# A change to a kernel

A Trainium2 kernel in raw Bass. Each change is traced through the code before it is run; then its result is given, and at the end why.

## The inputs

From the reference program:

~~~python
kernel_name = 'mk_xattn_ffn_d1_seqx_r4_265d83'
~~~

The reference program's inputs, by name, type and shape:

~~~text
x: float32 [16, 128, 256]
ctx_1024: float32 [16, 128, 256]
L0_xattn_igate_kernel: float32 [768, 8]
L0_xattn_igate_bias: float32 [8]
L0_xattn_fgate_kernel: float32 [768, 8]
L0_xattn_fgate_bias: float32 [8]
L0_ffn_switch_w: float32 [256, 8]
L0_ffn_switch_b: float32 [8]
L0_ffn_w1: float32 [8, 256, 1024]
L0_ffn_b1: float32 [8, 1024]
L0_ffn_w2: float32 [8, 1024, 256]
L0_ffn_b2: float32 [8, 256]
~~~

## The kernel

This version passes the check below. Parts that the changes do not touch are left out, as marked.

~~~python
from contextlib import ExitStack
import concourse.bass as bass
from concourse import mybir
ALU = mybir.AluOpType
ACT = mybir.ActivationFunctionType
AX_X = mybir.AxisListType.X
F32 = mybir.dt.float32
F16 = mybir.dt.float16
BF16 = mybir.dt.bfloat16
I32 = mybir.dt.int32
U32 = mybir.dt.uint32
P = 128
NH = 8
HD = 32
G = P // HD
LN_EPS = 1e-5
MASKED = -1e30
TOKEN_SCALE = 2048.0
GW = 96
ds = bass.ds
def xattn_ffn_kernel(nc, x, ctx_in, ig_w, ig_b, fg_w, fg_b, sw_w, sw_b, w1, b1, w2, b2, out):
    B, S, D = x.shape
    E, _, F = w1.shape
    N = B * S
    KC = D // P
    FC = F // P
    NT = N // P
    TILES = NT + E - 1
    BH = B * NH
    TP = 24
    NOWHERE = 2 * N
    PAIRS = B // 2
    HALF = KC * F
    W1HI, W2HI, W1LO, W2LO = 0, HALF, 2 * HALF, 3 * HALF
    assert S == P and BH == P and KC == 2 and FC * D == HALF and E == PAIRS and E == NH
# ... lines 36 to 39 left out
    transposed_dram = nc.dram_tensor("transposed_dram", (B, P, 2 * D), F32, kind="Internal").ap()
# ... lines 41 to 43 left out
    with ExitStack() as stack:
        def sb(name, shape, dt=F32):
            return stack.enter_context(nc.sbuf_tensor(name, shape, dt))
        def sem(name):
            return stack.enter_context(nc.semaphore(name))
        psum = stack.enter_context(nc.psum_tensor("psum", [P, 8, 512], F32))
        weights = sb("weights", [P, E + 1, 4 * HALF], F16)
        rows = sb("rows", [P, B, D])
        ident = sb("ident", [P, P])
        ident16 = sb("ident16", [P, P], F16)
        identb = sb("identb", [P, P], BF16)
        upto = sb("upto", [P, P])
        before = sb("before", [P, P], BF16)
        ones32 = sb("ones32", [P, P])
        onesb = sb("onesb", [P, P], BF16)
        mask = sb("mask", [P, G, P], BF16)
        gates = sb("gates", [P, 2, BH])
        exp_negmax = sb("exp_negmax", [P, BH])
        logits = sb("logits", [P, B, E])
        gate_bias = sb("gate_bias", [P, 2, NH])
        router_bias = sb("router_bias", [P, E])
        router_w = sb("router_w", [P, KC, GW])
        b1_cols = sb("b1_cols", [P, E * FC])
        square_sums = sb("square_sums", [P, E, 2])
        partial_sums = sb("partial_sums", [P, 2])
        head_norm = sb("head_norm", [P, 2, NH])
        head_rms = sb("head_rms", [P, 2, NH])
        weight_scale = sb("weight_scale", [P, E, 2])
        eps_col = sb("eps_col", [P, 2])
        exponent = sb("exponent", [P, 2], I32)
        tile_expert = sb("tile_expert", [P, 32], I32)
        stat6 = sb("stat6", [P, 2, 6])
        moments = sb("moments", [P, 2, 2])
        WORDS = 9536
        shared = sb("shared", [P, WORDS])
        class Region:
            def __init__(self, at=0):
                self.at = at
            def __call__(self, shape, dt=F32):
# ... lines 83 to 85 left out
                words = n * (2 if dt in (F16, BF16) else 4) // 4
# ... lines 87 to 102 left out
        junk = r([HALF], F16)
# ... lines 104 to 118 left out
        magnitude, decayed, log1p, log_forget, cum, a_rows, run_max, rest, cum_max = (r([P]) for _ in range(9))
        r = Region()
        top, total, prob, position, smallest = (r([B]) for _ in range(5))
        diff, chance, key, onehot, place, totals_et, scan, inside, base_et, spare = (r([BH]) for _ in range(10))
        onehot_b = r([BH], BF16)
        zeros128 = r([P])
        expert_no = r([BH])
        tile_edge = r([P])
        tile_no = r([32, E])
# ... lines 128 to 136 stand in the diff
        spread = shared[:, r.at:r.at + B * 4 * TP // 2].bitcast(F16).rearrange("p (b v s) -> p b v s", b=B, v=4)
        r.at += B * 4 * TP // 2
        chosen = r([4 * TP])
        target_f = r([TP])
        gather_u = sb("gather_u", [P, TP], U32)
        scatter_u = sb("scatter_u", [P, TP], U32)
        probs = sb("probs", [P, TP])
        gather_now = sb("gather_now", [P, 4], U32)
        scatter_now = sb("scatter_now", [P, 4], U32)
        r = Region()
        tok16 = r([2, 2 * D], F16)
        tok_cols = r([2, 2 * KC * P], F16)
        hidden = r([2, FC * P])
        hid16 = r([2, 2 * FC * P], F16)
        y_tile = r([2, D])
        row_ring = r([4, D])
        b2_rows = r([E, D])
        gelu_scale = sb("gelu_scale", [P, E])
        hidden_scale = sb("hidden_scale", [P, E])
# ... lines 156 to 161 stand in the diff
        cum_ps, igt_ps, cmt_ps = psum[:, 5, 0:P], psum[:, 6, 0:P], psum[:, 7, 0:P]
        add_ps = [psum[:, 0, :], psum[:, 1, :]]
        score_ps = [psum[:, 2, :], psum[:, 3, :]]
        head_ps = [psum[:, 4, :], psum[:, 5, :]]
        ncols_ps = psum[:, 6, :]
# ... lines 167 to 173 stand in the diff
        tokc_ps = [psum[:, 4, 0:256].bitcast(F16), psum[:, 5, 0:256].bitcast(F16)]
        y_ps = [psum[:, 6, :], psum[:, 7, :]]
        gate_w_in = sem("gate_w_in")
# ... lines 177 to 179 left out
        b1_ready = sem("b1_ready")
# ... lines 181 to 200 left out
        vec2 = sem("vec2")
# ... lines 202 to 211 left out
        scores_done = sem("scores_done")
# ... lines 213 to 225 left out
        hi_ready = sem("hi_ready")
        lo_ready = sem("lo_ready")
        vec4 = sem("vec4")
# ... lines 229 to 234 stand in the diff
        route_ready = sem("route_ready")
        scales_ready = sem("scales_ready")
        x1_stored = sem("x1_stored")
# ... lines 238 to 254 left out
        def at(first, n):
            return slice(first, first + n) if isinstance(first, int) else ds(first, n)
# ... lines 257 to 266 left out
        def has(n, low, high):
            return not isinstance(n, int) or low <= n < high
        def peeled(eng, body, first, loop_first, loop_last, last):
            for i in range(first, loop_first):
                body(i)
            with eng.Fori(loop_first, loop_last) as i:
                body(i)
            for i in range(loop_last, last):
                body(i)
# ... lines 276 to 284 left out
        def in_fours(eng, body, first, stop, last):
            fours = (stop - first) // 4
            for s in range(first):
                body(s, s % 4)
            with eng.Fori(first // 4, first // 4 + fours) as i:
                for u in range(4):
                    body(4 * i + u, u)
            for s in range(first + 4 * fours, last):
                body(s, s % 4)
        class TileExperts:
# ... lines 295 to 297 left out
            def load(self, s, u):
                self.eng.reg_load(self.regs[u % 4], tile_expert[0:1, at(s, 1)])
                return self.of(u)
            def of(self, u):
                return self.eng.snap(self.regs[u % 4], min_val=0, max_val=E - 1)
# ... lines 303 to 305 left out
        def _(sp):
            def load(landed, source, i, q, target):
                if has(i, 1, PAIRS):
                    sp.wait_ge(landed[q], 16 * i)
                    sp.sem_inc(waited[2], 1)
                sp.dma_start(target, source[at(2 * i + q, 1)].rearrange("a s d -> (a s) d")).then_inc(landed[q], 16)
            def loads(i, m):
                for q in range(2):
                    if has(i, 0, PAIRS - 1):
                        load(x_in, x, i + 1, q, row(2 * (i + 1) + q, 0, D))
                    if has(i, 2, PAIRS):
# ... lines 317 to 323 stand in the diff
                landed, source, n = ((w1_in, w1_v, KC), (w2_in, w2_v, FC))[j]
                if e > 0:
                    sp.wait_ge(landed, 16 * e)
                sp.dma_start(raw(e)[:, HALF * j:HALF * (j + 1)].rearrange("p (n d) -> p n d", n=n),
                             source[e]).then_inc(landed, 16)
            for q in range(2):
                load(x_in, x, 0, q, row(q, 0, D))
            in_twos(sp, loads, 2, PAIRS - 1, PAIRS)
            def qk_loads(i, q):
                b = 2 * i + q
                if has(i, 1, PAIRS):
                    sp.wait_ge(scores_done, KC * (b - 1))
                one = transposed_dram[at(b, 1)].rearrange("a p c -> (a p) c")
                for g in range(G):
                    sp.dma_start(q_diag[HD * g:HD * (g + 1), q, :].rearrange("p (k c) -> p k c", k=KC)[
                                     :, :, P * g:P * (g + 1)],
                                 one[HD * g:HD * (g + 1), 0:D].rearrange("p (k s) -> p k s", k=KC)
                                 ).then_inc(scores_in[q], 16)
                sp.dma_start(k_cols[:, q, :], one[:, D:2 * D]).then_inc(scores_in[q], 16)
# ... lines 343 to 355 left out
            def attention(i):
                early = isinstance(i, int) and i + 3 < E
                if early:
                    weight_load(i + 3, 0)
                if has(i, 1, PAIRS):
                    qk_loads(i, 0)
                    exponent_loads(i, 0)
                if has(i, 2, PAIRS + 1):
                    v_load(i - 1, 1)
                if early:
                    weight_load(i + 3, 1)
                if has(i, 1, PAIRS):
                    qk_loads(i, 1)
                    exponent_loads(i, 1)
                    v_load(i, 0)
                if has(i, 3, PAIRS + 3):
                    x1_store(i - 3)
                if has(i, 4, PAIRS + 4):
                    normed_store(i - 4)
# ... lines 375 to 390 left out
            sp.wait_ge(presets_ready, 1)
            for q in range(2):
                v_load(0, q)
# ... lines 394 to 406 stand in the diff
            attention(0)
            peeled(sp, attention, 1, 5, PAIRS, PAIRS + 4)
            sp.wait_ge(row_in[0], 16)
            sp.dma_start(b2_rows.rearrange("p e d -> p (e d)"),
                         b2.rearrange("e d -> (e d)").partition_broadcast(P)).then_inc(b2_in, 16)
            for q in range(2):
                sp.wait_ge(y_stored[q], 16 * ((TILES + 1 - q) // 2))
        @block.gpsimd
        def _(pool):
            chain = [0]
            def link(ins):
                chain[0] += 1
                ins.then_inc(pool_step, 1)
                pool.wait_ge(pool_step, chain[0])
# ... lines 421 to 423 left out
            nc.gpsimd.memset(ones32[:], 1.0)
# ... lines 425 to 428 left out
            nc.gpsimd.affine_select(out=upto[:], in_=ones32[:], compare_op=ALU.is_ge, fill=0.0, base=0,
# ... lines 430 to 446 left out
            def lo(e, h):
                pool.wait_ge(hi_ready, 2 * e + h + 1)
                if not (isinstance(e, int) and e == 0):
                    pool.wait_ge(lo_ready, 2 * e)
                nc.gpsimd.tensor_tensor(part(e, W1LO + HALF * h, HALF), raw(e)[:, HALF * h:HALF * (h + 1)],
                                        part(e, W1HI + HALF * h, HALF), ALU.subtract).then_inc(lo_ready, 1)
            def residual(j):
                by_head = heads.rearrange("p q (h d) -> p (q h) d", h=NH)
                pool.wait_ge(rms_ready, j + 1)
                nc.gpsimd.tensor_tensor(
                    by_head, by_head,
                    head_rms[:].rearrange("p q h -> p (q h)").unsqueeze(2).broadcast_to([P, 2 * NH, HD]),
                    ALU.mult).then_inc(heads_normed, 1)
                pool.wait_ge(heads_normed, j + 1)
                pool.sem_inc(waited[1], 1)
                two = rows[:, at(2 * j, 2), :]
                nc.gpsimd.tensor_tensor(two, two, heads, ALU.add).then_inc(x1_ready, 1)
            def attention(i):
# ... lines 465 to 473 stand in the diff
            nc.gpsimd.iota(tile_edge, pattern=[[0, E], [P, B]], base=0, channel_multiplier=0,
                           allow_small_or_imprecise_dtypes=True)
            nc.gpsimd.iota(tile_no, pattern=[[1, 32], [0, E]], base=0, channel_multiplier=0,
                           allow_small_or_imprecise_dtypes=True)
            nc.gpsimd.iota(place_no, pattern=[[1, P]], base=0, channel_multiplier=0,
                           allow_small_or_imprecise_dtypes=True)
            nc.gpsimd.iota(slot_no, pattern=[[1, TP]], base=0, channel_multiplier=0,
                           allow_small_or_imprecise_dtypes=True)
            nc.gpsimd.iota(values[:, :, 0], pattern=[[P, B]], base=1, channel_multiplier=1,
# ... lines 483 to 485 left out
            nc.gpsimd.tensor_tensor(spread, in_tile.unsqueeze(2).broadcast_to([P, B, 4, TP]),
                                    values.unsqueeze(3).broadcast_to([P, B, 4, TP]),
                                    ALU.mult).then_inc(spread_ready, 1)
# ... lines 489 to 493 left out
            def move_rows(s, u):
                if has(s, 0, TILES - 4):
# ... lines 496 to 498 left out
                if has(s, 4, TILES + 4):
                    pool.wait_ge(y_ready, s - 3)
                    pool.sem_inc(waited[1], 1)
                    pool.indirect_dma_start(out=out_f, out_offset=bass.IndirectOffsetOnAxis(
                        ap=scatter_now[:, u:u + 1], axis=0), in_=y_tile[:, u % 2, :], in_offset=None,
                        bounds_check=last_token, oob_is_err=False,
                        compute_op=ALU.add).then_inc(y_stored[u % 2], 16)
            pool.wait_ge(normed_stored, 16 * PAIRS)
            pool.wait_ge(x1_stored, 16 * PAIRS)
            pool.wait_ge(route_ready, 1)
            for s in range(4):
                gather(s, s, gather_u[:, s:s + 1])
            in_fours(pool, move_rows, 4, TILES - 4, TILES + 4)
        @block.scalar
        def _(act):
# ... lines 514 to 529 left out
            def columns(i):
                for q in range(2):
                    t = 2 * i + q
                    act.wait_ge(cols_done, t + 1)
                    if not (isinstance(i, int) and i == 0):
# ... lines 535 to 540 left out
            def squares(e, j):
                act.wait_ge((w1_in, w2_in)[j], 16 * (e + 1))
                if j == 0 and has(e, 1, E):
                    act.wait_ge(logits_done, e)
                if j == 1 or not (isinstance(e, int) and e == 0):
                    act.wait_ge(sq_done, 2 * e + j)
                nc.scalar.activation(junk, raw(e)[:, HALF * j:HALF * (j + 1)], ACT.Square,
                                     accum_out=partial_sums[:, j:j + 1]).then_inc(sq_done, 1)
            act.wait_ge(eps_ready, 1)
            norm_pair(0)
            act.dma_start(router_w[:, :, 0:E], sw_w.rearrange("(k p) e -> p k e", p=P)).then_inc(consts_in, 16)
            act.dma_start(b1_rows[0:E * FC, :], b1.rearrange("e (c p) -> (e c) p", p=P)).then_inc(consts_in, 16)
            act.dma_start(router_bias[:], sw_b.partition_broadcast(P)).then_inc(consts_in, 16)
# ... lines 554 to 565 stand in the diff
                for k in range(KC):
                    act.wait_ge(add_done, KC * b + k + 1)
                    if k == 0 and not (isinstance(b, int) and b < 2):
# ... lines 569 to 571 left out
            def hi(e, h):
                act.wait_ge(scaled, 2 * e + h + 1)
                if h == 0 and not (isinstance(e, int) and e == 0):
# ... lines 575 to 577 left out
            def attention(i):
                if has(i, 0, PAIRS):
                    decays(2 * i, 0)
                if has(i, 1, E + 1):
                    hi(i - 1, 0)
                if has(i, 4, PAIRS + 4):
                    act.wait_ge(ncols_done, i - 3)
                    if has(i, 5, PAIRS + 4):
                        act.wait_ge(logits_done, i)
                    nc.scalar.activation(normed_cols, ncols_ps, ACT.Copy).then_inc(ncols_ready, 1)
                if has(i, 0, E - 1):
                    squares(i + 1, 0)
                if has(i, 0, PAIRS):
                    decays(2 * i + 1, 1)
                if has(i, 1, E + 1):
                    hi(i - 1, 1)
                if has(i, 0, E - 1):
                    squares(i + 1, 1)
                if has(i, 1, PAIRS + 1):
                    act.wait_ge(rms_sums, i)
                    nc.scalar.activation(head_rms[:], head_rms[:], ACT.Ln, scale=1.0 / HD,
                                         bias=eps_col[:, 1:2]).then_inc(rms_ln_done, 1)
                    act.wait_ge(rms_ln_done, i)
                    nc.scalar.activation(head_rms[:], head_rms[:], ACT.Exp, scale=-0.5).then_inc(rms_ready, 1)
                if has(i, 2, PAIRS + 2):
                    rstd(i - 2 + PAIRS)
            peeled(act, attention, 0, 5, PAIRS - 1, PAIRS + 4)
            act.wait_ge(diff_ready, 1)
            nc.scalar.activation(chance, diff, ACT.Exp).then_inc(chance_ready, 1)
            experts = TileExperts(act)
            def gelu(s, q):
                e = experts.load(s, q)
                for c in range(FC):
                    if c % 4 == 0:
                        act.wait_ge(hidden_done[c // 4], s + 1)
                        if not (isinstance(s, int) and s < 2):
                            act.wait_ge(hid_ready[c // 4], s - 1)
                    ins = nc.scalar.activation(
                        hidden[:, q, P * c:P * (c + 1)], hidden_ps[q][c // 4][:, P * (c % 4):P * (c % 4 + 1)],
                        ACT.Gelu_apprx_tanh, bias=b1_cols[:, ds(e * FC + c, 1)], scale=gelu_scale[:, ds(e, 1)])
                    if c % 4 == 3:
                        ins.then_inc(gelu_ready[c // 4], 1)
            act.wait_ge(scales_ready, 1)
            in_fours(act, lambda s, u: gelu(s, u % 2), 4, TILES, TILES)
        @block.tensor
        def _(pe):
            pe.wait_ge(ident_ready, 1)
            def turn(i, m, q):
                t = 2 * i + q
# ... lines 627 to 637 left out
            def gate(i, q):
                t = 2 * i + q
                pe.wait_ge(cols_ready, t + 1)
                if not (isinstance(t, int) and t < 2):
# ... lines 642 to 646 left out
            def gates_pair(i, m):
# ... lines 648 to 651 left out
                if has(i, 0, 1) and isinstance(i, int):
# ... lines 653 to 657 left out
            nc.tensor.transpose(b1_ps[:, 0:E * FC], b1_rows[0:E * FC, :],
                                ident[0:E * FC, 0:E * FC]).then_inc(b1_done, 1)
            pe.wait_ge(presets_ready, 1)
            pe.wait_ge(log_forget_ready, 1)
            nc.tensor.matmul(cum_ps, log_forget, upto[:], start=True, stop=True)
# ... lines 663 to 668 stand in the diff
                                        start=True, stop=True)
            def scores(i, q):
                b = 2 * i + q
                pe.wait_ge(scores_in[q], 16 * SCORE_DMAS * (i + 1))
                for k in range(KC):
                    if not (isinstance(b, int) and b == 0):
# ... lines 675 to 680 left out
                for k in range(KC):
                    if not (isinstance(b, int) and b == 0):
# ... lines 683 to 686 left out
            def values(i, q):
# ... lines 688 to 690 left out
                if not (isinstance(b, int) and b < 2):
# ... lines 692 to 699 left out
            def attention(i):
                if has(i, 0, E) or has(i, 5, PAIRS + 5):
                    if has(i, 1, PAIRS + 5):
                        pe.wait_ge(logits_read, i)
                    else:
                        pe.wait_ge(exp_negmax_ready, 1)
                if has(i, 5, PAIRS + 5):
                    pe.wait_ge(ncols_ready, i - 4)
                    for q in range(2):
                        for k in range(KC):
                            last = nc.tensor.matmul(
                                logit_ps[:, GW * q:GW * (q + 1)],
                                normed_cols[:, D * q + P * k:D * q + P * (k + 1)],
                                router_w[:, k, :], start=(k == 0), stop=(k == KC - 1))
                if has(i, 0, E):
                    last = sums(i)
                if has(i, 0, E) or has(i, 5, PAIRS + 5):
                    last.then_inc(logits_done, 1)
                if has(i, 4, PAIRS + 4):
                    pe.wait_ge(normed_ready, i - 3)
                    if has(i, 5, PAIRS + 4):
                        pe.wait_ge(ncols_ready, i - 4)
                    for q in range(2):
                        for k in range(KC):
                            last = nc.tensor.transpose(ncols_ps[:, D * q + P * k:D * q + P * (k + 1)],
                                                       normed[:, q, P * k:P * (k + 1)], ident[:])
                    last.then_inc(ncols_done, 1)
                if has(i, 0, PAIRS):
                    scores(i, 0)
                if has(i, 1, PAIRS + 1):
                    values(i - 1, 1)
                if has(i, 0, PAIRS):
                    scores(i, 1)
                    values(i, 0)
            peeled(pe, attention, 0, 5, PAIRS, PAIRS + 5)
# ... lines 735 to 742 stand in the diff
                for b in range(B // 2 * h, B // 2 * (h + 1)):
                    last = nc.tensor.matmul(chosen_ps, at_place[:, b, :], spread[:, b, :, :].rearrange("p v s -> p (v s)"),
                                            start=(b == 0), stop=(b == B - 1))
            last.then_inc(chosen_done, 1)
            pe.wait_ge(route_ready, 1)
            pe.wait_ge(lo_ready, 2 * E)
            def turn_tokens(s, q):
                pe.wait_ge(tok_ready, s + 1)
                if not (isinstance(s, int) and s < 2):
# ... lines 752 to 757 left out
            def up(s, q, e, c):
                if c == 0:
                    pe.wait_ge(tokc_ready, s + 1)
                    if not (isinstance(s, int) and s < 2):
# ... lines 762 to 773 left out
            def down(s, q, e, c):
                if c == 0 and not (isinstance(s, int) and s < 2):
# ... lines 776 to 779 left out
                for j, out_, w in ((0, y_ps[q], both[:, 1::2, D * c:D * (c + 1)]),
                                   (1, y_ps[q][:, 0:D], both[:, 1, D * c:D * (c + 1)]))[::-1 if c == FC - 1 else 1]:
                    last = nc.tensor.matmul(out_, hid16[:, q, FC * P * j + P * c:FC * P * j + P * (c + 1)], w,
                                            start=(c == 0 and j == 0), stop=(c == FC - 1 and j == 0))
                if c % 4 == 3:
                    last.then_inc(down_done[c // 4], 1)
            experts = TileExperts(pe)
# ... lines 787 to 793 stand in the diff
                    if has(s, 0, TILES):
# ... lines 795 to 804 stand in the diff
            def link(sem_, ins):
                steps[sem_.name] = steps.get(sem_.name, 0) + 1
                ins.then_inc(sem_, 1)
                dve.wait_ge(sem_, steps[sem_.name])
            nc.vector.memset(router_w[:, :, E:], 0.0)
            nc.vector.memset(gate_w[:, :, 2 * NH:], 0.0)
            def gate_weights():
# ... lines 812 to 814 left out
                nc.vector.tensor_tensor(gate_w[:, KC:2 * KC, 0:2 * NH],
                                        gate_raw[:, 1, :].rearrange("p (k h) -> p k h", k=KC),
                                        gate_raw[:, 2, :].rearrange("p (k h) -> p k h", k=KC),
                                        ALU.add).then_inc(gate_w_ready, 1)
            def read_gates(i):
                for q in range(2):
                    t = 2 * i + q
                    dve.wait_ge(gates_done, t + 1)
                    nc.vector.tensor_tensor(gates[:, :, at(NH * t, NH)],
                                            gates_ps[q][:, 0:2 * NH].rearrange("p (j h) -> p j h", j=2),
                                            gate_bias[:], ALU.add).then_inc(gates_read, 1)
            def norm_pair(i):
                if has(i, 1, PAIRS + 1):
                    dve.wait_ge(rstd_ready, i)
                    for q in range(2):
# ... lines 830 to 832 left out
                        nc.vector.tensor_scalar(xn_tile[:, q, :], row(t, 0, D), moments[:, q, 0:1],
                                                moments[:, q, 1:2], ALU.subtract, ALU.mult).then_inc(xn_ready, 1)
# ... lines 835 to 854 left out
            peeled(dve, norm_pair, 2, 2, PAIRS, PAIRS + 2)
            dve.wait_ge(gates_read, B)
            nc.vector.scalar_tensor_tensor(magnitude, gates[:, 1, :], -1.0, gates[:, 1, :], ALU.mult,
# ... lines 858 to 862 left out
            link(vec2, nc.vector.tensor_copy(cum, cum_ps))
            link(vec2, nc.vector.tensor_tensor(a_rows, igt_ps, cum, ALU.subtract))
            link(vec2, nc.vector.tensor_tensor_scan(run_max, a_rows, a_rows, -3.0e38, ALU.max, ALU.max))
            nc.vector.tensor_tensor(cum_max, cum, run_max, ALU.add).then_inc(cum_max_ready, 1)
            for parts, source, sign, ready in ((neg_parts, run_max, -1.0, neg_ready), (a_parts, a_rows, 1.0, a_ready)):
                link(vec2, nc.vector.tensor_scalar(parts[:, 0, :], source, sign, None, ALU.mult))
                link(vec2, nc.vector.scalar_tensor_tensor(rest, source, sign, parts[:, 0, :],
                                                          ALU.mult, ALU.subtract))
# ... lines 871 to 876 stand in the diff
                for k in range(KC):
                    dve.wait_ge(decay_ready, KC * b + k + 1)
                    dve.wait_ge(scores_done, KC * b + k + 1)
                    half = decay[:, q, G * P * k:G * P * (k + 1)]
                    nc.vector.scalar_tensor_tensor(half, score_ps[k], HD ** -0.5, half, ALU.mult,
                                                   ALU.mult).then_inc(product_ready, 1)
            def after_heads(j):
# ... lines 884 to 888 left out
                def divide():
                    dve.wait_ge(heads_done, 2 * j + 2)
                    for sign in (-1.0, 1.0):
                        for q in range(2):
                            sums = head_ps[q][:, ROW_SUM:ROW_SUM + 2 * NH:2]
                            other = exp_negmax[:, at(NH * (2 * j + q), NH)] if sign < 0 else head_norm[:, q, :]
                            ins = nc.vector.scalar_tensor_tensor(head_norm[:, q, :], sums, sign, other,
                                                                 ALU.mult, ALU.max)
                        chain(ins)
                    chain(nc.vector.tensor_scalar(head_norm[:], head_norm[:], 1e-6, None, ALU.add))
                    chain(nc.vector.reciprocal(head_norm[:], head_norm[:]))
                    if not (isinstance(j, int) and j == 0):
                        dve.wait_ge(x1_ready, j)
                    for q in range(2):
                        ins = nc.vector.tensor_tensor(
                            heads[:, q, :].rearrange("p (h d) -> p h d", h=NH),
                            head_ps[q][:, 0:D].rearrange("p (h d) -> p h d", h=NH),
                            head_norm[:, q, :].unsqueeze(2).broadcast_to([P, NH, HD]), ALU.mult)
                    ins.then_inc(heads_scaled, 1)
                def sum_squares():
                    dve.wait_ge(heads_scaled, j + 1)
                    both = heads.rearrange("p q d -> p (q d)")
                    chain(nc.vector.tensor_tensor(squared, both, both, ALU.mult))
                    nc.vector.tensor_reduce(head_rms[:].rearrange("p q h -> p (q h)"),
                                            squared.rearrange("p (h d) -> p h d", d=HD), AX_X,
                                            ALU.add).then_inc(rms_sums, 1)
                return divide, sum_squares
            def stats_x1(j):
                if not (isinstance(j, int) and j == 0):
# ... lines 918 to 929 left out
            def norm_x1(j):
                dve.wait_ge(rstd_ready, PAIRS + j + 1)
                if not (isinstance(j, int) and j == 0):
                    dve.wait_ge(ncols_done, j)
                    dve.wait_ge(normed_stored, 16 * j)
                for q in range(2):
                    ins = nc.vector.tensor_scalar(normed[:, q, :], row(2 * j + q, 0, D), moments[:, q, 0:1],
                                                  moments[:, q, 1:2], ALU.subtract, ALU.mult)
                ins.then_inc(normed_ready, 1)
            def attention(i):
                if has(i, 0, PAIRS):
                    products(2 * i, 0)
                divide = sum_squares = lambda: None
                if has(i, 1, PAIRS + 1):
                    divide, sum_squares = after_heads(i - 1)
                if has(i, 3, PAIRS + 3):
                    norm_x1(i - 3)
                if has(i, 2, PAIRS + 2):
                    stats_x1(i - 2)
                if has(i, 0, E) or has(i, 5, PAIRS + 5):
                    dve.wait_ge(logits_done, i + 1)
                if has(i, 5, PAIRS + 5):
                    ins = nc.vector.tensor_tensor(
                        logits[:, at(2 * (i - 5), 2), :],
                        logit_ps[:, 0:2 * GW].rearrange("p (q e) -> p q e", q=2)[:, :, 0:E],
                        router_bias[:].unsqueeze(1).broadcast_to([P, 2, E]), ALU.add)
                if has(i, 0, E):
                    nc.vector.tensor_copy(square_sums[:, at(i, 1), :].rearrange("p a j -> p (a j)"),
                                          logit_ps[:, SUMS:SUMS + 2])
                    ins = nc.vector.tensor_scalar(exponent[:], logit_ps[:, SUMS:SUMS + 2].bitcast(I32), 24, None,
                                                  ALU.logical_shift_right)
                if has(i, 0, E) or has(i, 5, PAIRS + 5):
                    ins.then_inc(logits_read, 1)
                if has(i, 0, E):
                    dve.wait_ge(logits_read, i + 1)
                    scale = weight_scale[:, at(i, 1), :].rearrange("p a j -> p (a j)")
                    nc.vector.tensor_scalar(scale.bitcast(I32), exponent[:], -float(1 << 23), float(204 << 23),
                                            ALU.mult, ALU.add).then_inc(scale_ready, 1)
                divide()
                if has(i, 0, PAIRS):
                    products(2 * i + 1, 1)
                sum_squares()
                if has(i, 0, E):
                    dve.wait_ge(scale_ready, i + 1)
# ... lines 974 to 980 stand in the diff
            link(vec4, nc.vector.tensor_reduce(top, logits[:], AX_X, ALU.max))
            nc.vector.tensor_tensor(by_tile(diff), logits[:], wide(top), ALU.subtract).then_inc(diff_ready, 1)
            dve.wait_ge(diff_ready, 1)
            dve.wait_ge(numbers_ready, 1)
            link(vec4, nc.vector.tensor_scalar(key, diff, 0.0, float(E), ALU.is_lt, ALU.mult))
            link(vec4, nc.vector.tensor_tensor(key, key, expert_no, ALU.add))
            link(vec4, nc.vector.tensor_reduce(smallest, by_tile(key), AX_X, ALU.min))
# ... lines 988 to 990 left out
            link(vec4, nc.vector.tensor_reduce(total, by_tile(chance), AX_X, ALU.add))
            link(vec4, nc.vector.reciprocal(prob, total))
            link(vec4, nc.vector.tensor_copy(values[:, :, 1], prob))
# ... lines 994 to 1017 stand in the diff
            nc.vector.memset(zeros128, 0.0)
            link(vec4, nc.vector.tensor_copy(by_expert(totals_et), by_tile(total_ps).rearrange("p b e -> p e b")))
            link(vec4, nc.vector.tensor_tensor_scan(scan, totals_et, zeros128, 0.0, ALU.add, ALU.add))
            link(vec4, nc.vector.tensor_tensor(inside, scan, totals_et, ALU.subtract))
            link(vec4, nc.vector.tensor_tensor(counts, by_expert(scan)[:, :, B - 1], by_expert(inside)[:, :, 0],
                                               ALU.subtract))
            link(vec4, nc.vector.tensor_tensor(by_expert(spare), by_expert(tile_edge), wide_e(counts), ALU.is_lt))
            link(vec4, nc.vector.tensor_reduce(run_tiles, by_expert(spare), AX_X, ALU.add))
            link(vec4, nc.vector.tensor_tensor_scan(run_end, run_tiles, zeros128[:, 0:E], 0.0, ALU.add, ALU.add))
            link(vec4, nc.vector.tensor_tensor(run_start, run_end, run_tiles, ALU.subtract))
            link(vec4, nc.vector.tensor_scalar(run_start, run_start, float(P), None, ALU.mult))
            link(vec4, nc.vector.tensor_tensor(run_start, run_start, by_expert(inside)[:, :, 0], ALU.subtract))
            link(vec4, nc.vector.tensor_tensor(by_expert(base_et), by_expert(inside), wide_e(run_start), ALU.add))
            link(vec4, nc.vector.tensor_tensor(by_tile(place), by_tile(rank_ps),
                                               by_expert(base_et).rearrange("p e b -> p b e"), ALU.add))
            link(vec4, nc.vector.tensor_tensor(place, place, onehot, ALU.mult))
            link(vec4, nc.vector.tensor_reduce(position, by_tile(place), AX_X, ALU.add))
# ... lines 1035 to 1049 stand in the diff
            link(vec4, nc.vector.tensor_reduce(tile_expert_f, slot_cmp, AX_X, ALU.add))
            nc.vector.tensor_scalar(tile_expert[:], tile_expert_f, float(E - 1), None, ALU.min)
            dve.wait_ge(chosen_done, 1)
            link(vec4, nc.vector.tensor_copy(chosen, chosen_ps))
            number = chosen[:, 0:TP]
            nc.vector.tensor_scalar(gather_u[:], number, -1.0, 0.0, ALU.add, ALU.max).then_inc(route_ready, 1)
            link(vec4, nc.vector.tensor_scalar(target_f, number, 0.5, float(NOWHERE), ALU.is_lt, ALU.mult))
            link(vec4, nc.vector.scalar_tensor_tensor(target_f, number, -1.0, target_f, ALU.add, ALU.add))
# ... lines 1058 to 1064 stand in the diff
                q = u % 2
                dve.wait_ge(row_in[u], 4 * (s - u) + 16)
                if not (isinstance(s, int) and s < 2):
                    dve.wait_ge(tokc_done, s - 1)
                nc.vector.tensor_scalar(tok16[:, q, 0:D], row_ring[:, u, :], TOKEN_SCALE, None,
                                        ALU.mult).then_inc(tok_step, 1)
                if has(s, 0, TILES - 4):
                    nc.vector.tensor_copy(gather_now[:, u:u + 1], gather_u[:, at(s + 4, 1)])
                dve.wait_ge(tok_step, s + 1)
                nc.vector.scalar_tensor_tensor(tok16[:, q, D:2 * D], row_ring[:, u, :], TOKEN_SCALE,
                                               tok16[:, q, 0:D], ALU.mult, ALU.subtract).then_inc(tok_ready, 1)
            def token_cols(s, q):
                dve.wait_ge(tokc_done, s + 1)
                if not (isinstance(s, int) and s < 2):
                    dve.wait_ge(hidden_done[1], s - 1)
                nc.vector.tensor_copy(tok_cols[:, q, :], tokc_ps[q]).then_inc(tokc_ready, 1)
            def split_hidden(s, q, e, h):
                dve.wait_ge(gelu_ready[h], s + 1)
                if not (isinstance(s, int) and s < 2):
                    dve.wait_ge(down_done[h], s - 1)
                a, b = FC * P // 2 * h, FC * P // 2 * (h + 1)
                nc.vector.tensor_scalar(hid16[:, q, a:b], hidden[:, q, a:b], hidden_scale[:, ds(e, 1)], None,
                                        ALU.mult).then_inc(hid_step[h], 1)
                dve.wait_ge(hid_step[h], s + 1)
                nc.vector.scalar_tensor_tensor(hid16[:, q, FC * P + a:FC * P + b], hidden[:, q, a:b],
                                               hidden_scale[:, ds(e, 1)], hid16[:, q, a:b],
                                               ALU.mult, ALU.subtract).then_inc(hid_ready[h], 1)
            def finish(s, u, e):
                q = u % 2
                dve.wait_ge(down_done[1], s + 1)
                if not (isinstance(s, int) and s < 2):
                    dve.wait_ge(y_stored[q], 16 * (s // 2))
                nc.vector.scalar_tensor_tensor(y_tile[:, q, :], y_ps[q][:, D:], y_scale[:, ds(e, 1)],
                                               b2_rows[:, ds(e, 1), :].rearrange("p a d -> p (a d)"),
                                               ALU.mult, ALU.add).then_inc(y_step[0], 1)
                nc.vector.tensor_copy(scatter_now[:, u:u + 1], scatter_u[:, at(s, 1)])
                dve.wait_ge(y_step[0], s + 1)
                nc.vector.scalar_tensor_tensor(y_tile[:, q, :], y_ps[q][:, 0:D], y_scale[:, ds(e, 1)],
                                               y_tile[:, q, :], ALU.mult, ALU.add).then_inc(y_step[1], 1)
                dve.wait_ge(y_step[1], s + 1)
                nc.vector.tensor_scalar(y_tile[:, q, :], y_tile[:, q, :], probs[:, at(s, 1)], None,
                                        ALU.mult).then_inc(y_ready, 1)
            experts = TileExperts(dve)
            def ffn(s, u):
                q = u % 2
                if has(s, 3, TILES + 3):
                    finish(s - 3, (u - 3) % 4, experts.of(u - 3))
                if has(s, 1, TILES + 1):
                    split_hidden(s - 1, 1 - q, experts.of(u - 1), 1)
                if has(s, 0, TILES - 2):
                    tokens(s + 2, (u + 2) % 4)
                if has(s, 0, TILES - 1):
                    token_cols(s + 1, 1 - q)
                if has(s, 0, TILES):
                    split_hidden(s, q, experts.load(s, u), 0)
# ... lines 1120 to 1123 left out
            in_fours(dve, ffn, 4, TILES - 6, TILES + 3)
# ... lines 1125 to 1146 left out
~~~

## The check

Each version is built for the chip and then run in the instruction-level simulator with its race detector on. The run must end, and the outputs must be finite and agree with the reference within bounds. A version can fail by a data race, a semaphore race, a deadlock, NaN or inf, wrong values, a read of memory that it has not written, or a refusal by the build. The simulator fills memory that was never written with NaN and refuses most reads of bytes that still belong to an earlier tile.

## Change 1, to the kernel above

~~~diff
--- before.py
+++ after.py
@@ -128,9 +128,10 @@
         slot_cmp = r([32, E])
         tile_expert_f = r([32])
         counts, run_tiles, run_end, run_start = (r([E]) for _ in range(4))
-        tile_f, place_f = r([B]), r([B])
+        tile_f = r([B])
+        tile16, place16 = r([B], F16), r([B], F16)
         position_i = r([B], I32)
-        place_no, slot_no = r([P]), r([TP])
+        place_no, slot_no = r([P], F16), r([TP], F16)
         values = r([B, 4], F16)
         in_tile = r([B, TP], F16)
         at_place = r([B, P], F16)
@@ -156,6 +157,7 @@
         y_scale = sb("y_scale", [P, E])
         scale_tmp = sb("scale_tmp", [P, 4, E])
         b1_partial = sb("b1_partial", [P, E])
+        b1_sums = sb("b1_sums", [P, E])
         cols_ps = [psum[:, 0, :], psum[:, 1, :]]
         gates_ps = [psum[:, 2, :], psum[:, 3, :]]
         b1_ps = psum[:, 4, :]
@@ -167,7 +169,7 @@
         logit_ps = psum[:, 7, :]
         ROW_SUM = 384
         SUMS = 448
-        b1sum_ps = psum[:, 5, 0:E]
+        b1sum_ps = psum[:, 3, 0:E]
         rank_ps, total_ps = psum[:, 0, 0:P], psum[:, 1, 0:P]
         chosen_ps = psum[:, 2, 0:4 * TP]
         hidden_ps = [[psum[:, 0, :], psum[:, 1, :]], [psum[:, 2, :], psum[:, 3, :]]]
@@ -229,6 +231,7 @@
         diff_ready, chance_ready = sem("diff_ready"), sem("chance_ready")
         onehot_ready, ranks_done = sem("onehot_ready"), sem("ranks_done")
         b1_partial_ready, b1_summed = sem("b1_partial_ready"), sem("b1_summed")
+        b1_sums_ready = sem("b1_sums_ready")
         numbers_ready = sem("numbers_ready")
         in_tile_ready, spread_ready = sem("in_tile_ready"), sem("spread_ready")
         at_place_ready, chosen_done = sem("at_place_ready"), sem("chosen_done")
@@ -317,7 +320,8 @@
                         sp.wait_ge(cols_done, 2 * i + q - 3)
                         sp.sem_inc(waited[2], 1)
                     load(ctx_landed, ctx_in, i, q, ctx_tile(m, q))
-                if isinstance(i, int) and i < 2:
+                if isinstance(i, int) and i in (0, 1, PAIRS - 1):
+                    i = min(i, 2)
                     weight_load(i, 0)
                     weight_load(i, 1)
             def weight_load(e, j):
@@ -394,13 +398,11 @@
             for q in range(2):
                 sp.wait_ge(cols_stored[q], 16 * PAIRS)
             qk_loads(0, 0)
-            qk_loads(0, 1)
-            weight_load(2, 0)
-            weight_load(2, 1)
             sp.wait_ge(neg_ready, 1)
             sp.dma_start(negmax_dram.rearrange("m r i -> r m i"), neg_parts).then_inc(parts_stored, 16)
             sp.wait_ge(a_ready, 1)
             sp.dma_start(decay_dram, a_parts).then_inc(parts_stored, 16)
+            qk_loads(0, 1)
             sp.wait_ge(parts_stored, 32)
             for q in range(2):
                 exponent_loads(0, q)
@@ -465,9 +467,11 @@
                 if has(i, 2, PAIRS + 2):
                     residual(i - 2)
                 if has(i, 1, E + 1):
-                    for h in range(2):
-                        lo(i - 1, h)
+                    lo(i - 1, 0)
+                    if has(i, 1, E):
+                        lo(i - 1, 1)
             peeled(pool, attention, 1, 2, PAIRS, PAIRS + 2)
+            lo(E - 1, 1)
             pool.wait_ge(heads_done, B)
             nc.gpsimd.iota(expert_no, pattern=[[0, B], [1, E]], base=0, channel_multiplier=0,
                            allow_small_or_imprecise_dtypes=True)
@@ -554,12 +558,12 @@
             peeled(act, norm_pair, 1, 2, PAIRS, PAIRS + 1)
             act.wait_ge(b1_done, 1)
             nc.scalar.activation(b1_cols[:], b1_ps[:, 0:E * FC], ACT.Copy).then_inc(b1_ready, 1)
-            squares(0, 0)
-            squares(0, 1)
             act.wait_ge(magnitude_ready, 1)
             nc.scalar.activation(decayed, magnitude, ACT.Exp).then_inc(act2, 1)
             act.wait_ge(act2, 1)
             nc.scalar.activation(log1p, decayed, ACT.Ln, bias=1.0).then_inc(act2, 1)
+            squares(0, 0)
+            squares(0, 1)
             act.wait_ge(cum_max_turned, 1)
             nc.scalar.activation(exp_negmax[:], cmt_ps, ACT.Exp, scale=-1.0).then_inc(exp_negmax_ready, 1)
             def decays(b, q):
@@ -663,6 +667,8 @@
             nc.tensor.transpose(igt_ps, gates[:, 0, :], ident[:]).then_inc(gates_turned, 1)
             pe.wait_ge(cum_max_ready, 1)
             nc.tensor.transpose(cmt_ps, cum_max, ident[:]).then_inc(cum_max_turned, 1)
+            pe.wait_ge(b1_partial_ready, 1)
+            nc.tensor.matmul(b1sum_ps, ones32[:], b1_partial[:], start=True, stop=True).then_inc(b1_summed, 1)
             def sums(e):
                 pe.wait_ge(sq_done, 2 * (e + 1))
                 return nc.tensor.matmul(logit_ps[:, SUMS:SUMS + 2], ones32[:], partial_sums[:],
@@ -735,8 +741,6 @@
             pe.wait_ge(onehot_ready, 1)
             nc.tensor.matmul(rank_ps, before[:], onehot_b, start=True, stop=True)
             nc.tensor.matmul(total_ps, onesb[:], onehot_b, start=True, stop=True).then_inc(ranks_done, 1)
-            pe.wait_ge(b1_partial_ready, 1)
-            nc.tensor.matmul(b1sum_ps, ones32[:], b1_partial[:], start=True, stop=True).then_inc(b1_summed, 1)
             pe.wait_ge(spread_ready, 1)
             for h in range(2):
                 pe.wait_ge(at_place_ready, h + 1)
@@ -787,7 +791,7 @@
             def ffn(s, u):
                 q = u % 2
                 if has(s, 0, TILES):
-                    e_up = experts.load(s, u)
+                    e_up = experts.of(u)
                 if has(s, 2, TILES + 2):
                     e_down = experts.of(u - 2)
                 for c in range(FC):
@@ -795,10 +799,12 @@
                         up(s, q, e_up, c)
                     if c == FC // 2 and has(s, 0, TILES - 1):
                         turn_tokens(s + 1, 1 - q)
+                        experts.load(s + 1, u + 1)
                     if has(s, 2, TILES + 2):
                         down(s - 2, q, e_down, c)
             turn_tokens(0, 0)
-            in_fours(pe, ffn, 4, TILES, TILES + 2)
+            experts.load(0, 0)
+            in_fours(pe, ffn, 4, TILES - 1, TILES + 2)
         @block.vector
         def _(dve):
             steps = {}
@@ -871,6 +877,12 @@
                 link(vec2, nc.vector.tensor_copy(parts[:, 1, :], rest))
                 nc.vector.tensor_tensor(parts[:, 2, :], rest, parts[:, 1, :], ALU.subtract).then_inc(ready, 1)
                 dve.wait_ge(ready, 1)
+            dve.wait_ge(b1_ready, 1)
+            link(vec2, nc.vector.tensor_tensor(rest[:, 0:E * FC], b1_cols[:], b1_cols[:], ALU.mult))
+            nc.vector.tensor_reduce(b1_partial[:], rest[:, 0:E * FC].rearrange("p (e c) -> p e c", e=E), AX_X,
+                                    ALU.add).then_inc(b1_partial_ready, 1)
+            dve.wait_ge(b1_summed, 1)
+            nc.vector.tensor_copy(b1_sums[:], b1sum_ps).then_inc(b1_sums_ready, 1)
             dve.wait_ge(consts_in, 16 * SMALL_LOADS)
             POST = 5
             def products(b, q):
@@ -974,7 +986,24 @@
                     for j in range(2):
                         words = raw(i)[:, HALF * j:HALF * (j + 1)]
                         nc.vector.tensor_scalar(words, words, scale[:, j:j + 1], None, ALU.mult).then_inc(scaled, 1)
-            peeled(dve, attention, 0, 5, PAIRS, PAIRS + 5)
+            def scales():
+                dve.wait_ge(b1_sums_ready, 1)
+                bound, bits, inverse = scale_tmp[:, 0, :], scale_tmp[:, 1, :].bitcast(I32), scale_tmp[:, 2, :]
+                link(vec4, nc.vector.tensor_scalar(bound, square_sums[:, :, 0], 256.0, None, ALU.mult))
+                link(vec4, nc.vector.tensor_tensor(bound, b1_sums[:], bound, ALU.add))
+                link(vec4, nc.vector.tensor_scalar(bound, bound, 2.0, None, ALU.mult))
+                link(vec4, nc.vector.tensor_scalar(bits, bound.bitcast(I32), 24, None, ALU.logical_shift_right))
+                link(vec4, nc.vector.tensor_scalar(hidden_scale[:].bitcast(I32), bits, -float(1 << 23), float(204 << 23),
+                                                   ALU.mult, ALU.add))
+                link(vec4, nc.vector.reciprocal(inverse, weight_scale[:, :, 0]))
+                link(vec4, nc.vector.tensor_scalar(gelu_scale[:], inverse, 1.0 / TOKEN_SCALE, None, ALU.mult))
+                link(vec4, nc.vector.reciprocal(inverse, hidden_scale[:]))
+                link(vec4, nc.vector.reciprocal(bound, weight_scale[:, :, 1]))
+                nc.vector.tensor_tensor(y_scale[:], inverse, bound, ALU.mult).then_inc(scales_ready, 1)
+            peeled(dve, attention, 0, 5, PAIRS, PAIRS + 3)
+            scales()
+            for i in range(PAIRS + 3, PAIRS + 5):
+                attention(i)
             dve.wait_ge(logits_read, PAIRS + 5)
             by_tile = lambda v: v.rearrange("p (b e) -> p b e", e=E)
             wide = lambda v: v.unsqueeze(2).broadcast_to([P, B, E])
@@ -994,24 +1023,6 @@
             link(vec4, nc.vector.tensor_tensor(prob, prob, values[:, :, 1], ALU.subtract))
             link(vec4, nc.vector.tensor_copy(values[:, :, 2], prob))
             nc.vector.tensor_tensor(values[:, :, 3], prob, values[:, :, 2], ALU.subtract)
-            dve.wait_ge(b1_ready, 1)
-            link(vec4, nc.vector.tensor_tensor(spare[:, 0:E * FC], b1_cols[:], b1_cols[:], ALU.mult))
-            nc.vector.tensor_reduce(b1_partial[:], spare[:, 0:E * FC].rearrange("p (e c) -> p e c", e=E), AX_X,
-                                    ALU.add).then_inc(b1_partial_ready, 1)
-            def scales():
-                dve.wait_ge(b1_summed, 1)
-                bound, bits, inverse = scale_tmp[:, 0, :], scale_tmp[:, 1, :].bitcast(I32), scale_tmp[:, 2, :]
-                link(vec4, nc.vector.tensor_scalar(bound, square_sums[:, :, 0], 256.0, None, ALU.mult))
-                link(vec4, nc.vector.tensor_tensor(bound, b1sum_ps, bound, ALU.add))
-                link(vec4, nc.vector.tensor_scalar(bound, bound, 2.0, None, ALU.mult))
-                link(vec4, nc.vector.tensor_scalar(bits, bound.bitcast(I32), 24, None, ALU.logical_shift_right))
-                link(vec4, nc.vector.tensor_scalar(hidden_scale[:].bitcast(I32), bits, -float(1 << 23), float(204 << 23),
-                                                   ALU.mult, ALU.add))
-                link(vec4, nc.vector.reciprocal(inverse, weight_scale[:, :, 0]))
-                link(vec4, nc.vector.tensor_scalar(gelu_scale[:], inverse, 1.0 / TOKEN_SCALE, None, ALU.mult))
-                link(vec4, nc.vector.reciprocal(inverse, hidden_scale[:]))
-                link(vec4, nc.vector.reciprocal(bound, weight_scale[:, :, 1]))
-                nc.vector.tensor_tensor(y_scale[:], inverse, bound, ALU.mult).then_inc(scales_ready, 1)
             by_expert = lambda v: v.rearrange("p (e b) -> p e b", e=E)
             wide_e = lambda v: v.unsqueeze(2).broadcast_to([P, E, B])
             dve.wait_ge(ranks_done, 1)
@@ -1035,15 +1046,16 @@
             link(vec4, nc.vector.tensor_copy(position_i, position))
             link(vec4, nc.vector.tensor_scalar(position_i, position_i, P.bit_length() - 1, None,
                                                ALU.logical_shift_right))
+            nc.vector.tensor_copy(tile16, position_i)
             link(vec4, nc.vector.tensor_copy(tile_f, position_i))
             nc.vector.tensor_tensor(in_tile, slot_no.unsqueeze(1).broadcast_to([P, B, TP]),
-                                    tile_f.unsqueeze(2).broadcast_to([P, B, TP]),
+                                    tile16.unsqueeze(2).broadcast_to([P, B, TP]),
                                     ALU.is_equal).then_inc(in_tile_ready, 1)
-            link(vec4, nc.vector.scalar_tensor_tensor(place_f, tile_f, -float(P), position, ALU.mult, ALU.add))
+            link(vec4, nc.vector.scalar_tensor_tensor(place16, tile_f, -float(P), position, ALU.mult, ALU.add))
             for h in range(2):
                 half = slice(B // 2 * h, B // 2 * (h + 1))
                 nc.vector.tensor_tensor(at_place[:, half, :], place_no.unsqueeze(1).broadcast_to([P, B // 2, P]),
-                                        place_f[:, half].unsqueeze(2).broadcast_to([P, B // 2, P]),
+                                        place16[:, half].unsqueeze(2).broadcast_to([P, B // 2, P]),
                                         ALU.is_equal).then_inc(at_place_ready, 1)
             link(vec4, nc.vector.tensor_tensor(slot_cmp, run_end.unsqueeze(1).broadcast_to([P, 32, E]), tile_no,
                                                ALU.is_le))
@@ -1058,7 +1070,6 @@
             nc.vector.tensor_copy(scatter_u[:], target_f)
             link(vec4, nc.vector.tensor_reduce(probs[:], chosen[:, TP:].rearrange("p (v s) -> p s v", v=3), AX_X,
                                                ALU.add))
-            scales()
             dve.wait_ge(route_ready, 1)
             dve.wait_ge(scales_ready, 1)
             def tokens(s, u):
~~~

### Trace

1. Hunks in order.
 - Region: `tile_f` stays F32; `tile16`, `place16`, `place_no`, `slot_no` become F16.
 - New `b1_sums` [P, E]; `b1sum_ps` moves from bank 5 to bank 3; new semaphore `b1_sums_ready`.
 - SP: weights 2 load at i = PAIRS-1 of the input loads; `qk_loads(0, 1)` moves behind the parts stores.
 - Pool: `lo(E-1, 1)` leaves the loop.
 - ACT: `squares(0, *)` move behind the Ln.
 - PE: the b1 sum matmul moves before `attention`; expert register loads go one tile ahead; loop stop becomes TILES-1.
 - DVE: b1 squares, reduce and a copy of `b1sum_ps` come before `attention`; `scales()` runs after trip PAIRS+2; F16 one-hot operands.

2. F16 numbers. `words = n * 2 // 4` gives 8 for [B] with B = 16, 12 for `slot_no`, 64 for `place_no`: whole words. Values are at most 127, exact in fp16. The iotas write `place_no` and `slot_no` before `numbers_ready`, the same producers as before. The region shrinks.

3. `tensor_copy(tile16, position_i)` has no increment. The next op, `tile_f`, is linked on vec4 and waited for. The Trainium skill says the VectorE queue is strict FIFO, and an op between the producer and the reader is present as well. `place16` is linked itself. Closed.

4. SP weight loads. With B = 16, PAIRS = 8. Calls at i = 0, 1, 7 give e = 0, 1, 2; e = 2 waits `landed` >= 32, satisfied by loads 0 and 1. `attention(0)` goes on with e = 3. `i` is rebound only after its last printed use. `raw` is defined in left-out lines, so its aliasing cannot be checked here.

5. SP order: does waiting on `neg_ready` and `a_ready` before `qk_loads(0, 1)` form a cycle? Both are raised by DVE from the gates chain, which needs PE's `cum_ps` and `igt_ps`, not scores. No cycle.

6. Pool `lo`. Trip 1: lo(0,0), lo(0,1). Trip 8: lo(7,0) only, since `has(8, 1, 8)` is false. The tail runs trip 9, then lo(7,1), which waits `hi_ready` 16 and `lo_ready` 14. Total 16 = `2 * E`, which PE waits for. ACT issues hi(7,1) at trip 8. Closed by that count.

7. PE experts. load(0,0), then within tile s load(s+1, u+1) into regs[(u+1)%4]. `e_up` uses u and `e_down` uses u-2, which is u+2 mod 4: distinct. TILES = 23: loop covers 4..19, tail 20..24, and the guard stops the load after tile 22. `tile_expert` is written before `route_ready` on DVE, which PE has waited for.

8. `scales()`. It reads `square_sums` and `weight_scale` for e = 0..7, written in trips 0..7, while it runs after trip 10. Trip 7 of `weight_scale` was waited for by `scale_ready`. `b1_sums_ready` is 1 by then. Its outputs have separate buffers, and ACT and DVE wait on `scales_ready`. The left `vec4` chain just counts earlier. Closed.

9. b1 chain for a deadlock. ACT: `b1_done` then `b1_ready`. DVE: waits `b1_ready`, squares into `rest[:, 0:E*FC]`, reduces, increments `b1_partial_ready`. PE: waits `cum_max_ready` (before this in DVE), transposes, waits `b1_partial_ready`, multiplies, increments `b1_summed`. DVE: waits it and copies. `rest` was last read by the a_parts op, waited through `ready`. It is [P] wide; FC * D = KC * F with D = 256 is true for any FC, and E*FC must fit 128 and the old `ident[0:E*FC]` slice already needs that. No cycle.

10. Bank 3 before the new matmul: it was `gates_ps[1]`. DVE waited `gates_read` B before making `magnitude`, and PE waited `log_forget_ready` after that. The earlier readers are ordered.

11. Bank 3 after the new matmul: `score_ps = [psum[:, 2, :], psum[:, 3, :]]`. DVE reads with `nc.vector.tensor_copy(b1_sums[:], b1sum_ps).then_inc(b1_sums_ready, 1)`. Which PE wait puts `scores(0, 0)`, k = 1, after this read? The only printed waiter on `b1_sums_ready` is DVE itself in `scales()`, and the name is new, so left-out unchanged PE lines cannot use it.

12. PE path after the b1 matmul:
 - `pe.wait_ge(exp_negmax_ready, 1)`: from ACT, which depends on `cum_max_turned`, an earlier PE op.
 - `sums(0)`: waits `sq_done` 2, ACT on weight loads only.
 - `scores(0, 0)`: waits `scores_in[0]`, from the SP loads. Those follow `neg_ready`, `a_ready` and `parts_stored`; the last DVE event in that chain is `a_ready`, before the b1 squares and therefore before the copy.
 - Inside the loops the release waits are under `if not (isinstance(b, int) and b == 0)`, skipped at b = 0.

13. Could another DVE event after the copy carry the order? Following the copy, DVE waits `consts_in`, then enters `products(0, 0)`, whose first increment is `product_ready` and which itself needs `scores_done` 1 for k = 0. No DVE increment falls between the copy and that product. The k = 1 score at b = 0 has its guarded wait skipped, so this increment does not protect it either. For b = 1 and later, product waits would cover the bank.

14. So the DVE read of psum[:, 3, 0:8] and the PE write of score_ps[1] for b = 0 are unordered. In time, the DMA round trips make the read probably first, but no semaphore states it. The Trainium skill's PSUM page says the hardware does not arbitrate between TensorE writes and VectorE reads on one bank and quadrant, and that software must guard the bank. Formerly the b1 matmul used bank 5 after attention and its routing waits; the move to bank 3 ahead of scores creates the exposure.

15. Remaining place: ACT `squares` after the Ln still precede `exp_negmax_ready`; `junk` aliasing against `log1p` and `decayed` sits in left-out region lines and is not resolved.

16. Weighing: numerics, counts and register rotation hold. The unguarded pair on bank 3 is present on every schedule as an unordered access, and a race detector should meet it at the first scores. The forecast is a data race between the `b1_sums` copy and the first k = 1 score matmul.

Verdict before the run: it fails with a data race (chance of passing: 17 in 100).

### Result

The version failed with a data race.

~~~text
PsumBankConflict: PSUM bank conflict (core 0): PE WRITE(psum) and the earlier DVE READ(psum) both use PSUM bank 3, partitions 0-31, and nothing orders them: the earlier instruction is DVE instruction #85 and engine PE is only synchronized with DVE instructions through #84.
Prior Instruction I-6309 : DVE TensorCopy wait:S[b1_summed]>=1 out=[dt.float32@b1_sums_set:[[8, 128], [1, 8]]] in=[dt.float32@psum_set+1536:[[4096, 128], [1, 8]]]  update:S[b1_sums_ready]++1
Current Instruction I-2134 :  PE Matmult out=[dt.float32@psum_set+1536:[[4096, 128], [1, 512]]] in=[dt.float32@shared_set+512:[[9536, 128], [1, 512]], dt.float32@shared_set+2176:[[9536, 128], [1, 128]]] start_tensor_calc=True stop_tensor_calc=True tile_size=(128, 128) tile_position=(0, 0)  update:S[scores_done]++1
~~~

## Trying a fix

Steps 11 to 14 found this: DVE #85 is the `b1_sums` copy from bank 3, and the PE write to `psum_set+1536` is the first k = 1 score. PE knows DVE only through #84, the reduce. PE needs `b1_sums_ready` 1 before its scores.

~~~diff
--- before.py
+++ after.py
@@ -738,4 +738,5 @@
                     scores(i, 1)
                     values(i, 0)
+            pe.wait_ge(b1_sums_ready, 1)
             peeled(pe, attention, 0, 5, PAIRS, PAIRS + 5)
             pe.wait_ge(onehot_ready, 1)
~~~

The copy carries the increment, so PE enters `attention` only after the bank 3 read is complete, and every later score inherits that order. No cycle arises: the copy needs only `b1_summed`, raised earlier on PE, and the count stays at 1. The remaining risk is a fault that the stop hid, likely in left-out aliasing of `rest`, `junk` or `raw(2)`, or in the later routing. The printed counts hold, so passing is favoured. Chance of passing: 83 in 100.

The patched version read memory that it had not written, or went out of bounds.

~~~text
RuntimeError: Attempt to read data for sbuf tensor tile_expert (id: 30) accessed memory that's uninitialized
~~~

### A second try, on top of the first

The bank conflict no longer shows; the run now meets a fault that its stop hid. The message names `tile_expert` but not the reader. ACT's `gelu` starts with `experts.load(s, q)`, a `reg_load` from `tile_expert`, and waits only for `scales_ready` 1 first. The change moved `scales()` from after the routing to after trip 10 of `attention`, whereas `tile_expert[:]` is still written later, shortly before `route_ready`. So ACT, done with `chance`, can load while DVE is still routing; the `hidden_done` wait comes after the load. PE and DVE both wait for `route_ready`, and a DVE-queue wait on `chosen` lies between the write and that increment. ACT needs the same wait; moving `scales()` back would undo the change.

~~~diff
--- before.py
+++ after.py
@@ -623,4 +623,5 @@
                         ins.then_inc(gelu_ready[c // 4], 1)
             act.wait_ge(scales_ready, 1)
+            act.wait_ge(route_ready, 1)
             in_fours(act, lambda s, u: gelu(s, u % 2), 4, TILES, TILES)
         @block.tensor
~~~

`route_ready` follows the `tile_expert` write on DVE, so every ACT load then reads written words. The routing needs ACT only for `chance`, issued before the new wait, so no cycle forms, and the count of 1 is final. Writes of `hidden` stay behind `hidden_done`, hence behind DVE's reads of `chosen`. The shifted region and the look-ahead loads on PE have yet to run to the end; a further hidden fault is possible but less likely. Chance of passing: 85 in 100.

The patched version passed the check.

The pass bears out both orders; the patched version was not run on a chip. The patch cures both faults, keeps the change, and gives up `sums(0)` and the k = 0 score overlapping the copy. False: "The routing needs ACT only for `chance`": its `logits` also need ACT's `normed_cols`, likewise issued before the wait. No run tested the PE look-ahead loads or the F16 hunk alone.

## Why change 1 failed

The deciding rule is in the message and in the Trainium skill's PSUM page: accesses by two engines to one bank and 32-partition quadrant must be ordered. Before the change the b1 sum used bank 5 after `attention`, and PE's later write there, in `turn_tokens`, waited for `tok_ready`, which DVE raised after its read.

On a chip, an overlap would raise `PSUM_COLLISION` and could give wrong data. Whether the two meet in time was not run; nothing in the code excludes it.

The second fault's rule: a wait orders what follows it only behind what is ordered before the increment. `scales()` stood after the routing, so `scales_ready` also vouched for `tile_expert`; moved forward, it no longer did.

The trace in hindsight. The forecast was right, by the true cause: steps 11 and 13 decided it, with step 12 apart from the statements named below, and the message confirms the missing edge.

Step 8 is falsely closed: "ACT and DVE wait on `scales_ready`" is true, but it does not check what else that wait protected. The first try's run failed there, on `tile_expert`, and the patched version waits for `route_ready` as well.

Step 12 is false where it says "Those follow `neg_ready`, `a_ready` and `parts_stored`": `qk_loads(0, 0)` is issued before `sp.wait_ge(neg_ready, 1)`. Whether the `exponent_loads` also count in `scores_in` is left out. Its "ACT on weight loads only" is false as well: the change puts `squares(0, 0)` behind `act.wait_ge(magnitude_ready, 1)`. Neither slip puts PE behind the copy.

Step 13's remark on b = 1 and later rests on left-out waits, and steps 4 and 15 leave aliasing open.

To carry over. When a result moves to another PSUM bank or to an earlier place, find the waits that order its write and its reads against every other engine's accesses to that bank and quadrant, including trips where a guard skips the release wait. When a semaphore is raised earlier, recheck every buffer that its waiters read or write after the wait.
